# A change to a kernel

A Trainium2 kernel in raw Bass for eight cores. Each change is traced through the code before it is run; then its result is given, and at the end why.

## The inputs

From the reference program:

~~~python
kernel_name = 'mk_seq_postln_d1_jaxref_1024_c6b7c8'
~~~

The reference program's inputs, by name, type and shape, before any split over the cores:

~~~text
L0_attn_x: float32 [8, 2048, 1024]
L0_attn_Wq: float32 [1024, 1024]
L0_attn_bq: float32 [1024]
L0_attn_Wk: float32 [1024, 1024]
L0_attn_bk: float32 [1024]
L0_attn_Wv: float32 [1024, 1024]
L0_attn_bv: float32 [1024]
L0_attn_Wo: float32 [1024, 1024]
L0_attn_bo: float32 [1024]
L0_attn_Wrf: float32 [1, 16, 64, 64]
L0_ffn_base_W: float32 [1024, 1024]
L0_ffn_base_b: float32 [1024]
L0_ffn_disc_mu: float32 [8, 1024]
L0_ffn_disc_sigma: float32 [8, 1024]
L0_ffn_down_W: float32 [8, 1024, 64]
L0_ffn_down_b: float32 [8, 64]
L0_ffn_up_W: float32 [8, 64, 1024]
L0_ffn_up_b: float32 [8, 1024]
L0_ffn_conv_W: float32 [8, 1024, 1024]
L0_ffn_conv_b: float32 [8, 1024]
~~~

## The kernel

This version passes the check below. Parts that the changes do not touch are left out, as marked.

~~~python
from contextlib import ExitStack
import numpy as np
import concourse.bass as bass
import concourse.mybir as mybir
from concourse.bass_utils import run_bass_kernel_spmd
F32 = mybir.dt.float32
BF16 = mybir.dt.bfloat16
AF = mybir.ActivationFunctionType
ALU = mybir.AluOpType
AX = mybir.AxisListType
NCORES = 8
L = 2048
D = 1024
C = 8
LT = 16
# ... lines 16 to 24 left out
Y_MSTAT = 3072
Y_MCOLS = 3312
# ... lines 27 to 46 stand in the diff
        return nc.dram_tensor(name, shape, dt, kind="ExternalInput").ap()
    xT = din("xT", [128, C * L])
    xtok = din("xtok", [L, D])
    xtok_t = xtok.rearrange("(t p) d -> p t d", p=128)
    wq = din("wq", [128, C * D])
# ... lines 52 to 54 left out
    wbase = din("wbase", [128, C * D])
# ... lines 56 to 61 left out
    convb = din("convb", [E, D])
    identb = din("identb", [128, 128])
    negmask = din("negmask", [128, 128])
    onesf = din("onesf", [128, 128], F32)
# ... lines 66 to 72 stand in the diff
        def sb(name, shape, dt=BF16):
            return ctx.enter_context(nc.sbuf_tensor(name, shape, dt))
        def pst(name):
            return ctx.enter_context(nc.psum_tensor(name, [128, 512], F32))
        xt = sb("xt", [128, 16384])
        xr = sb("xr", [128, 16384])
        ekr = sb("ekr", [128, 16384])
        w1 = sb("w1", [128, 8192])
        w2 = sb("w2", [128, 8192])
        w3 = sb("w3", [128, 8192])
        w4 = sb("w4", [128, 8192])
        yt = sb("yt", [128, 8192])
        gt = sb("gt", [128, 8192])
        kring = sb("kring", [128, 3072])
        nring = sb("nring", [128, 1024])
        w0pb = sb("w0pb", [128, C * 128])
        smallsb = sb("smallsb", [128, 152], F32)
        identb_s = sb("identb_s", [128, 128])
        negmask_s = sb("negmask_s", [128, 128])
        onesf_s = sb("onesf_s", [128, 128], F32)
        blk1_s = sb("blk1_s", [128, 128], F32)
        pidx_s = sb("pidx_s", [128, 1], F32)
        eidx_s = sb("eidx_s", [128, 8], F32)
# ... lines 96 to 103 stand in the diff
        expidx = sb("expidx", [128, 1], mybir.dt.uint32)
        bdcol = sb("bdcol", [64, 1], F32)
        lnst = sb("lnst", [128, 80], F32)
        epscol = sb("epscol", [128, 1], F32)
# ... lines 108 to 110 left out
        mstat = yt.bitcast(F32)[:, Y_MSTAT:Y_MSTAT + 240]
        mcols = yt.bitcast(F32)[:, Y_MCOLS:Y_MCOLS + 16]
        lterm = yt.bitcast(F32)[:, Y_LTERM:Y_LTERM + 128]
# ... lines 114 to 122 stand in the diff
            return ctx.enter_context(nc.semaphore(name))
        d_const = sem("d_const")
# ... lines 125 to 129 left out
        d_xr = [sem(f"d_xr{i}") for i in range(4)]
        d_wv = sem("d_wv")
# ... lines 132 to 138 stand in the diff
        d_wct = [sem(f"d_wct{i}") for i in range(4)]
        d_wu = sem("d_wu")
# ... lines 141 to 145 left out
        dcol_mm = sem("dcol_mm")
        z_mm = sem("z_mm")
# ... lines 148 to 157 stand in the diff
        loss_mm = sem("loss_mm")
        m_mm = sem("m_mm")
        base_mm = sem("base_mm")
        h_mm = sem("h_mm")
        out_mm = sem("out_mm")
        k_ev = sem("k_ev")
# ... lines 164 to 170 stand in the diff
        lna = sem("lna")
        rsa = sem("rsa")
# ... lines 173 to 184 left out
        drow_ev = sem("drow_ev")
        dblk_ev = sem("dblk_ev")
# ... lines 187 to 201 stand in the diff
        e_ch = sem("e_ch")
# ... lines 203 to 206 left out
        st_ad = sem("st_ad")
# ... lines 208 to 211 left out
        phn = sem("phn")
# ... lines 213 to 217 left out
        def lnd(i):
# ... lines 219 to 240 stand in the diff
            return e[:, :, c * 128:c * 128 + 128]
# ... lines 242 to 245 left out
        def _(t):
            for i in range(33):
                if i < 32:
                    ltb, c = divmod(i, 8)
# ... lines 250 to 253 left out
                    elif c == 0:
                        t.wait_ge(d_xt[ltb - 1], 16)
                    for kc in range(C):
                        if i == 0 and kc % 2 == 0:
                            t.wait_ge(d_x0[kc // 2], 16)
                        mm = t.matmul(pb[i % 2][:, 0:512],
# ... lines 260 to 262 left out
                    mm.then_inc(k_mm, 1)
# ... lines 264 to 278 left out
            for g in range(16):
# ... lines 280 to 282 left out
                for lt in range(LT):
                    if g == 0 and lt % 4 == 0:
                        t.wait_ge(d_xr[lt // 4], 16)
                    mm = t.matmul(pb[g % 4][:, 0:512],
# ... lines 287 to 289 left out
                mm.then_inc(y_mm, 1)
                if g == 1:
                    t.wait_ge(acc_a, 24)
                    t.wait_ge(d_const, 80)
                    for c in range(C):
                        mm = t.matmul(pb[4][:, c:c + 1], acc[:, c * 128:c * 128 + 128],
                                      onesf_s[:, 0:1], start=True, stop=True)
                    mm.then_inc(dcol_mm, 1)
# ... lines 298 to 301 left out
                if g == 5:
                    t.wait_ge(d_ch, 5)
                    t.wait_ge(d_ident, 16)
                    for c in range(C):
                        t.matmul(pb[6 + c // 4][0:1, (c % 4) * 128:(c % 4) * 128 + 128],
# ... lines 307 to 312 stand in the diff
            t.wait_ge(drow_ev, 1)
            t.wait_ge(y_ev, 16)
            for s in range(C + 1):
                if s < C:
                    if s >= 2:
                        t.wait_ge(nt_ev, s - 1)
                    for kc in range(C):
                        b = kc * 1024 + s * 128
                        t.matmul(pb[s % 2][:, 0:128], w3[:, b:b + 128], yt[:, b:b + 128],
                                 start=(kc == 0), stop=False)
                    t.matmul(pb[s % 2][:, 0:128], kring[0:1, s * 128:s * 128 + 128],
                             kring[0:1, 2048 + s * 128:2176 + s * 128],
                             start=False, stop=True).then_inc(n_mm, 1)
# ... lines 326 to 331 stand in the diff
                        o = pb[2 + 2 * (c % 2) + half][:, 0:512]
                        mm = t.matmul(o, nring[:, c * 128:c * 128 + 128],
                                      w4[:, c * 1024 + half * 512:c * 1024 + half * 512 + 512],
                                      start=True, stop=(c > 0))
                        if c == 0:
                            mm = t.matmul(o, dprow[:],
                                          kring[0:1, 1024 + half * 512:1536 + half * 512],
                                          start=False, stop=True)
                        mm.then_inc(g_mm, 1)
# ... lines 341 to 347 stand in the diff
                t.wait_ge(x2t_ev, lt + 1)
                base(lt, oh, bank, True).then_inc(base_mm, 1)
# ... lines 350 to 391 stand in the diff
                if g in BSTEP:
# ... lines 393 to 460 stand in the diff
            for ltb in range(4):
                if ltb >= 2:
                    t.wait_ge(h_ev, ltb - 1)
                for kc in range(C):
                    mm = t.matmul(pb[6 + ltb % 2][0:64, 0:512],
                                  w3[:, W3_WD + kc * 64:W3_WD + kc * 64 + 64],
# ... lines 467 to 475 stand in the diff
                if kc % 2 == 0:
                    t.wait_ge(d_wct[kc // 2], 16)
                for oh in range(2):
                    mm = t.matmul(pb[6 + oh][0:65, 0:512],
# ... lines 480 to 482 left out
            mm.then_inc(m_mm, 1)
            for i, lt in enumerate(LAST):
                if i >= 4:
                    t.wait_ge(o_ap, i - 3)
                for oh in range(2):
                    bank = pb[2 * (i % 4) + oh]
# ... lines 489 to 503 left out
        def _(a):
            a.preload_act_table_set("natural_log_exp_and_others")
            a.wait_ge(d_const, 80)
            for i in range(33):
                if i < 32:
# ... lines 509 to 511 left out
                    a.activation(kt(i), pb[i % 2][:, 0:512], AF.Identity,
                                 bias=smallsb[:, 8 + i % 8:9 + i % 8], scale=1.0).then_inc(k_ev, 1)
                if i >= 1:
                    n = i - 1
                    a.wait_ge(ek_mm, n + 1)
                    a.activation(ek4(n), pb[2 + n % 2][:].rearrange("p (j f) -> p j f", j=4),
                                 AF.Exp, bias=0.0, scale=1.0).then_inc(ek_ex, 1)
            for g in range(16):
                half, kc = divmod(g, 8)
                a.wait_ge(y_mm, g + 1)
                a.activation(yt[:, kc * 1024 + half * 512:kc * 1024 + half * 512 + 512],
                             pb[g % 4][:, 0:512], AF.Identity, bias=0.0,
                             scale=1.0).then_inc(y_ev, 1)
            for c in range(C):
                a.wait_ge(g_mm, 2 * c + 1)
                a.activation(gt[:, c * 1024:c * 1024 + 512], pb[2 + 2 * (c % 2)][:, 0:512],
# ... lines 528 to 533 stand in the diff
                    a.wait_ge(nma, lt + 1)
                    a.activation(xr[:, lt * 1024:lt * 1024 + 512], zst[lt % 3][:, 0:512],
                                 AF.Identity, bias=ls[:, 16:17], scale=ls[:, 15:16])
# ... lines 537 to 558 stand in the diff
                    a.wait_ge(aga, lt + 1)
                    a.activation(ls[:, 14:15], ls[:, 13:14], AF.Ln, bias=epscol[:],
                                 scale=1.0).then_inc(lna, 1)
# ... lines 562 to 574 stand in the diff
                a.activation(w3[0:64, W3_H + ltb * 512:W3_H + ltb * 512 + 512],
                             pb[6 + ltb % 2][0:64, 0:512], AF.Relu, bias=bdcol[:],
                             scale=1.0).then_inc(h_ev, 1)
            a.wait_ge(m_mm, 1)
            a.activation(w3[0:64, W3_MSEL:W3_MSEL + 512], pb[6][0:64, 0:512], AF.Identity,
                         bias=0.0, scale=1.0)
            a.activation(w3[0:64, W3_MSEL + 512:W3_MSEL + 1024], pb[7][0:64, 0:512],
                         AF.Identity, bias=0.0, scale=1.0).then_inc(m_ev, 1)
            for s in range(LT + 1):
                if s >= 1:
# ... lines 585 to 589 left out
                    for oh in range(2):
                        x = a.activation(zst[i % 3][:, oh * 512:oh * 512 + 512],
                                         pb[2 * (i % 4) + oh][:, 0:512], AF.Identity,
                                         bias=ls[:, 16:17], scale=ls[:, 15:16])
                    x.then_inc(o_ap, 1)
                if s < LT:
                    ls = lns(s)
                    a.wait_ge(agb, s + 1)
                    a.activation(ls[:, 14:15], ls[:, 13:14], AF.Ln, bias=epscol[:],
                                 scale=1.0).then_inc(lnb, 1)
                    a.wait_ge(lnb, s + 1)
                    a.activation(ls[:, 15:16], ls[:, 14:15], AF.Exp, bias=0.0,
                                 scale=-0.5).then_inc(rsb, 1)
        @blk.vector
# ... lines 604 to 609 stand in the diff
                    if i >= 3:
                        v.wait_ge(ek_mm, i - 2)
                    v.tensor_mul(k2(i), kt(i), kt(i)).then_inc(k2_sq, 1)
                if i >= 1:
# ... lines 614 to 617 left out
                    if n < 8:
                        v.tensor_reduce(a_c, ek4(n).rearrange("p j f -> p f j"), AX.X,
                                        ALU.add).then_inc(acc_r, 1)
                    else:
                        v.tensor_reduce(acct[n % 2], ek4(n).rearrange("p j f -> p f j"), AX.X,
                                        ALU.add).then_inc(acc_r, 1)
# ... lines 624 to 628 left out
            v.tensor_copy(dcol[:, 0:8], pb[4][:, 0:8]).then_inc(d_ch, 1)
            v.wait_ge(z_mm, 1)
            v.reciprocal(dcol[:, 8:16], pb[5][:, 0:8]).then_inc(d_ch, 1)
            v.wait_ge(d_ch, 2)
            v.tensor_mul(dcol[:, 16:24], dcol[:, 0:8], dcol[:, 8:16]).then_inc(d_ch, 1)
            v.wait_ge(d_ch, 3)
            v.tensor_scalar(dcol[:, 16:24], dcol[:, 16:24], EPS_ATTN, None,
                            ALU.add).then_inc(d_ch, 1)
            v.wait_ge(d_ch, 4)
            v.tensor_copy(dbf[:, 0:8], dcol[:, 0:8])
            v.tensor_copy(dbf[:, 8:16], dcol[:, 16:24]).then_inc(d_ch, 1)
            v.wait_ge(drow_mm, 1)
            v.tensor_copy(kring[0:1, 2048:2560], pb[6][0:1, 0:512])
# ... lines 642 to 651 stand in the diff
                    if c == 0:
                        v.wait_ge(v_nz, 1)
                    v.wait_ge(n_mm, c + 1)
                    v.tensor_scalar(nring[0:64, c * 128:c * 128 + 64], pb[c % 2][0:64, 0:64],
                                    dcol[0:64, 8 + c:9 + c], None, ALU.mult)
                    v.tensor_scalar(nring[64:128, c * 128 + 64:c * 128 + 128],
                                    pb[c % 2][64:128, 64:128], dcol[64:128, 8 + c:9 + c], None,
                                    ALU.mult).then_inc(nt_ev, 1)
                if s >= 1:
                    c = s - 1
# ... lines 662 to 693 stand in the diff
                if 0 <= lt < LT and odd == 0:
                    ls = lns(lt)
                    v.wait_ge(rsa, lt + 1)
                    v.scalar_tensor_tensor(ls[:, 16:17], ls[:, 12:13], -1.0, ls[:, 15:16],
                                           ALU.mult, ALU.mult).then_inc(nma, 1)
                n = g - S_ADD
                if 0 <= n < 32:
                    lt, half = divmod(n, 2)
                    z = zst[lt % 3][:, half * 512:half * 512 + 512]
                    ls = lns(lt)
                    v.wait_ge(wo_mm, n + 1)
                    if lt >= 3:
                        v.wait_ge(x2_ap, lt - 2)
                    v.tensor_add(z, pb[5 + half][:, 0:512],
                                 xr[:, lt * 1024 + half * 512:lt * 1024 + half * 512 + 512]
                                 ).then_inc(res_ad, 1)
                    v.wait_ge(res_ad, n + 1)
                    v.bn_stats(ls[:, half * 6:half * 6 + 6], z).then_inc(bna, 1)
# ... lines 712 to 757 stand in the diff
            x.then_inc(m_ch, 1)
            m3 = mcols.rearrange("p (c k) -> p c k", c=C)
            v.wait_ge(m_ch, 1)
            v.tensor_mul(mtmp[:, 0:8], m3[:, :, 0], m3[:, :, 0]).then_inc(m_ch, 1)
            v.wait_ge(m_ch, 2)
            v.tensor_add(m3[:, :, 1], m3[:, :, 1], mtmp[:, 0:8]).then_inc(m_ch, 1)
# ... lines 764 to 766 left out
            v.tensor_mul(lt4[:, 1], iv3[:, :, 1, :],
                         m3[:, :, 0:1].to_broadcast([128, C, 8])).then_inc(l_ch, 2)
            v.wait_ge(l_ch, 2)
            v.tensor_reduce(lsum[:, 0:8], lterm.rearrange("p (k e) -> p e k", e=8), AX.X,
# ... lines 771 to 778 stand in the diff
            v.tensor_scalar(pick[:, 8:16], pb[6][:, 0:8], pick[:, 0:1], None,
                            ALU.is_equal).then_inc(e_ch, 1)
            v.wait_ge(e_ch, 2)
            v.scalar_tensor_tensor(pick[:, 16:24], pick[:, 8:16], -8.0, eidx_s[:], ALU.mult,
                                   ALU.add).then_inc(e_ch, 1)
            v.wait_ge(e_ch, 3)
            v.tensor_reduce(pick[:, 24:25], pick[:, 16:24], AX.X, ALU.min).then_inc(e_ch, 1)
# ... lines 786 to 791 left out
            v.tensor_mul(pick[0:64, 8:16], smallsb[0:64, 144:152],
# ... lines 793 to 799 stand in the diff
            v.tensor_add(bb, bb, w3[64:65, W3_CB:W3_CB + 1024]).then_inc(v_cb, 1)
# ... lines 801 to 807 left out
            for s in range(LT + 1):
                if s < LT:
# ... lines 810 to 813 left out
                    if lt < NST:
                        v.tensor_add(b0[:, 0:512], b0[:, 0:512], zf[lt][:, 0:512])
                        v.tensor_add(b1[:, 0:512], b1[:, 0:512],
                                     zf[lt][:, 512:1024]).then_inc(z_ad, 1)
                        z_done += 1
                if s >= 1:
# ... lines 820 to 822 left out
                    v.scalar_tensor_tensor(ls[:, 16:17], ls[:, 12:13], -1.0, ls[:, 15:16],
                                           ALU.mult, ALU.mult).then_inc(nmb, 1)
# ... lines 825 to 835 left out
        def _(sp):
            for dst, ext in ((smallsb, smalls), (onesf_s, onesf), (blk1_s, blk1),
                             (pidx_s, pidx), (eidx_s, eidx)):
                sp.dma_start(dst[:], ext).then_inc(d_const, 16)
# ... lines 840 to 848 left out
        def _(g):
            g.dma_start(w1[:, 0:1024], wk[:, 0:1024]).then_inc(d_wk[0], 16)
# ... lines 851 to 858 left out
            for i in range(1, 4):
                g.dma_start(xt[:, i * 4096:(i + 1) * 4096], xT[:, i * 4096:(i + 1) * 4096]
                            ).then_inc(d_xt[i - 1], 16)
            g.dma_start(identb_s[:], identb).then_inc(d_ident, 16)
# ... lines 863 to 876 stand in the diff
                g.wait_ge(rden, n + 1)
                g.tensor_mul(phi(n), phi(n), rd(n)).then_inc(phn, 1)
            by_row = bass.IndirectOffsetOnAxis(ap=rowidx[:, 0:1], axis=0)
            g.wait_ge(wo_mm, 32)
# ... lines 881 to 892 left out
def _chunkT(wT):
    m = wT.shape[1]
    return np.ascontiguousarray(
        wT.reshape(8, 128, m).transpose(1, 0, 2).reshape(128, 8 * m))
def prep_inputs(inp):
    f32 = np.float32
    Wq = np.asarray(inp["L0_attn_Wq"], f32)
# ... lines 900 to 902 left out
    Wrf = np.asarray(inp["L0_attn_Wrf"], f32)
# ... lines 904 to 910 stand in the diff
    shared["wo"] = _chunkT(Wo.T)
    shared["wbase"] = _chunkT(baseW.T)
# ... lines 913 to 956 left out
    shared["pidx"] = np.arange(128, dtype=f32).reshape(128, 1)
    shared["eidx"] = np.tile(np.arange(8, 16, dtype=f32), (128, 1))
    b1 = np.zeros((128, 128), f32)
# ... lines 960 to 971 stand in the diff
        m["xT"] = np.ascontiguousarray(
            x[b].T.reshape(8, 128, 4, 512).transpose(1, 2, 0, 3).reshape(128, 16384))
        m["xtok"] = np.ascontiguousarray(x[b])
# ... lines 975 to 981 left out
~~~

## The check

Each version is built for the chip and then run in the instruction-level simulator with its race detector on. The run must end, and the outputs must be finite and agree with the reference within bounds. A version can fail by a data race, a semaphore race, a deadlock, NaN or inf, wrong values, a read of memory that it has not written, or a refusal by the build. The simulator fills memory that was never written with NaN and refuses most reads of bytes that still belong to an earlier tile.

## Change 1, to the kernel above

~~~diff
--- before.py
+++ after.py
@@ -27,20 +27,21 @@
 Y_LTERM = 3328
 Y_DISC = 3456
 Y_MTMP = 3648
-S_TOK = 1
-S_FT = 10
-S_DEN = 11
-S_WO = 20
-S_ADD = 21
-S_RS = 22
-S_AP = 23
-S_X2T = 24
+S_EX = 1
+S_T = 2
+S_DEN = 3
+S_LN = 4
+S_WO = 7
+S_ADD = 8
+S_RS = 9
+S_AP = 10
+S_X2T = 11
 NSTEP = S_X2T + 31
-NST = 7
-HELD = (7, 8, 9)
-LAST = [7, 8, 9, 0, 10, 1, 11, 2, 12, 3, 13, 4, 14, 5, 15, 6]
+NST = 6
+HELD = (6, 7, 8)
+LAST = [6, 7, 8, 0, 9, 1, 10, 2, 11, 3, 12, 13, 4, 14, 15, 5]
 PART = (3, 7, 11, 14, 15)
-BSTEP = [33, 37, 42, 44, 45, 47, 49, 50, 52, 53]
+BSTEP = [33, 34, 35, 36, 37, 38, 39, 40]
 def build_program():
     nc = bass.Bass("TRN2", target_bir_lowering=False)
     def din(name, shape, dt=F32):
@@ -66,7 +67,6 @@
     pidx = din("pidx", [128, 1], F32)
     eidx = din("eidx", [128, 8], F32)
     blk1 = din("blk1", [128, 128], F32)
-    indhl = din("indhl", [32, C * 128])
     out = nc.dram_tensor("out", [L, D], F32, kind="ExternalOutput").ap()
     out_t = out.rearrange("(t p) d -> t p d", p=128)
     with ExitStack() as ctx:
@@ -96,8 +96,7 @@
         dcol = sb("dcol", [128, 24], F32)
         dbf = sb("dbf", [128, 16])
         dprow = sb("dprow", [1, 128])
-        mx = sb("mx", [128, 128], F32)
-        mxhl = sb("mxhl", [128, 256])
+        mx = sb("mx", [128, 24], F32)
         lsum = sb("lsum", [128, 16], F32)
         pick = sb("pick", [128, 32], F32)
         rowidx = sb("rowidx", [128, 1], mybir.dt.uint32)
@@ -114,9 +113,13 @@
         discw = yt.bitcast(F32)[:, Y_DISC:Y_DISC + 192]
         mtmp = yt.bitcast(F32)[:, Y_MTMP:Y_MTMP + 64]
         bb = w3.bitcast(F32)[64:65, W3_BB:W3_BB + 1024]
-        zf = [w2.bitcast(F32)[:, i * 1024:(i + 1) * 1024] for i in range(4)]
-        zf += [w4.bitcast(F32)[:, i * 1024:(i + 1) * 1024] for i in range(NST - 4)]
-        wc = ekr[:, 8192:16384]
+        zf = [w4.bitcast(F32)[:, i * 1024:(i + 1) * 1024] for i in range(4)]
+        zf += [ekr.bitcast(F32)[:, 4096 + i * 1024:5120 + i * 1024] for i in range(NST - 4)]
+        wc = ekr[:, 0:8192]
+        brow = ekr[0:64, 8192:9216]
+        btmp = ekr[32:33, 9216:10240]
+        ones33 = ekr[0:64, 10240:10368]
+        bq33 = gt[:, 4096:4624].rearrange("p (k c m) -> p k c m", k=2, c=C)
         pb = [pst(f"pb{i}") for i in range(8)]
         pbb = [p.bitcast(BF16) for p in pb]
         def sem(name):
@@ -132,7 +135,6 @@
         d_wq = sem("d_wq")
         d_wo = sem("d_wo")
         d_rows = sem("d_rows")
-        d_ind = sem("d_ind")
         d_wbase = sem("d_wbase")
         d_bb = sem("d_bb")
         d_wd = sem("d_wd")
@@ -148,10 +150,10 @@
         drow_mm = sem("drow_mm")
         n_mm = sem("n_mm")
         g_mm = sem("g_mm")
-        q_mm = sem("q_mm")
+        a_mm = sem("a_mm")
+        b_mm = sem("b_mm")
         s_mm = sem("s_mm")
-        mxt_mm = sem("mxt_mm")
-        st_mm = sem("st_mm")
+        t_mm = sem("t_mm")
         den_mm = sem("den_mm")
         wo_mm = sem("wo_mm")
         x2t_mm = sem("x2t_mm")
@@ -164,7 +166,8 @@
         ek_ex = sem("ek_ex")
         y_ev = sem("y_ev")
         g_eva = sem("g_eva")
-        q_ev = sem("q_ev")
+        t_ev = sem("t_ev")
+        x2t_ev = sem("x2t_ev")
         eq_ex = sem("eq_ex")
         den_ln = sem("den_ln")
         rden = sem("rden")
@@ -187,15 +190,17 @@
         nt_ev = sem("nt_ev")
         g_evv = sem("g_evv")
         v_disc = sem("v_disc")
+        b_col = sem("b_col")
+        a_ev = sem("a_ev")
+        b_z = sem("b_z")
+        b_hi = sem("b_hi")
+        b_ev = sem("b_ev")
         mx_rd = sem("mx_rd")
-        mx_hi = sem("mx_hi")
-        mx_lo = sem("mx_lo")
-        shf_ev = sem("shf_ev")
+        sub_ad = sem("sub_ad")
         res_ad = sem("res_ad")
         bna = sem("bna")
         aga = sem("aga")
         nma = sem("nma")
-        x2t_ev = sem("x2t_ev")
         mst_bn = sem("mst_bn")
         m_ch = sem("m_ch")
         l_ch = sem("l_ch")
@@ -219,22 +224,19 @@
             return kring.bitcast(F32)[:, (i % 2) * 512:(i % 2) * 512 + 512]
         def rd(i):
             return kring[:, 2048 + (i % 2) * 512:2560 + (i % 2) * 512]
-        def shf(ltb):
-            return nring[0:32, (ltb % 2) * 512:(ltb % 2) * 512 + 512]
-        def qt(i):
-            return ekr[:, (i % 12) * 512:(i % 12) * 512 + 512]
         def phi(i):
-            return ekr[:, 6144 + (i % 18) * 512:6656 + (i % 18) * 512]
+            return ekr[:, (i % 8) * 512:(i % 8) * 512 + 512]
+        def eqr(i):
+            return ekr[:, 4096 + (i % 3) * 512:4608 + (i % 3) * 512]
+        def subr(i):
+            return ekr.bitcast(F32)[:, 2816 + (i % 2) * 512:3328 + (i % 2) * 512]
         def dblk(c):
-            return ekr[:, 15360 + c * 128:15488 + c * 128]
+            return nring[:, c * 128:c * 128 + 128]
         def w0(c):
             return w0pb[:, c * 128:c * 128 + 128]
         def x2t(lt, kc):
             b = (lt // 4) * 4096 + kc * 512 + (lt % 4) * 128
             return xt[:, b:b + 128]
-        def mxpart(ltb, part):
-            m = mxhl[:, (ltb % 2) * 128:(ltb % 2) * 128 + 128]
-            return m.rearrange("p (j x) -> p j x", j=4)[:, :, part * 16:part * 16 + 16]
         def ek4(i):
             ltb, c = divmod(i, 8)
             e = ekr[:, ltb * 4096:ltb * 4096 + 4096].rearrange("p (j f) -> p j f", j=4)
@@ -307,6 +309,26 @@
                                  dbf[:, c:c + 1], identb_s[:], start=True, stop=True)
                     t.matmul(pb[4][0:1, 128:256], dbf[:, 8:9], identb_s[:], start=True,
                              stop=True).then_inc(drow_mm, 1)
+                if g >= 8:
+                    for i in (2 * g - 16, 2 * g - 15):
+                        qk, qh = divmod(i, 2)
+                        if i == 0:
+                            t.wait_ge(d_wq, 16)
+                            t.wait_ge(drow_ev, 1)
+                        if i >= 2:
+                            t.wait_ge(a_ev, i - 1)
+                        for j in range(4):
+                            wb = (qh * 4 + j) * 1024 + qk * 128
+                            mm = t.matmul(pb[6 + i % 2][:, j * 128:j * 128 + 128],
+                                          w2[:, wb:wb + 128], w0(qh * 4 + j), start=True,
+                                          stop=True)
+                        mm.then_inc(a_mm, 1)
+            t.wait_ge(b_col, 4)
+            for c in range(C):
+                o = pb[4 + c // 4][0:33, (c % 4) * 128:(c % 4) * 128 + 128]
+                t.matmul(o, bq33[:, 0, c, :], w0(c), start=True, stop=False)
+                mm = t.matmul(o, bq33[:, 1, c, :], w0(c), start=False, stop=True)
+            mm.then_inc(b_mm, 1)
             t.wait_ge(d_wv, 16)
             t.wait_ge(d_wo, 16)
             t.wait_ge(d_rows, 16)
@@ -326,6 +348,8 @@
                 if s >= 1:
                     c = s - 1
                     t.wait_ge(nt_ev, c + 1)
+                    if c == 1:
+                        t.wait_ge(b_ev, 1)
                     for half in range(2):
                         if c >= 2:
                             t.wait_ge((g_eva, g_evv)[half], c - 1)
@@ -341,7 +365,7 @@
             def base(lt, oh, bank, alone):
                 for kc in range(C):
                     wb = kc * 1024 + oh * 512
-                    mm = t.matmul(bank[:, 0:512], x2t(lt, kc), w1[:, wb:wb + 512],
+                    mm = t.matmul(bank[:, 0:512], x2t(lt, kc), w2[:, wb:wb + 512],
                                   start=(kc == 0), stop=(alone and kc == C - 1))
                 return mm
             def base_aside(lt, oh, bank):
@@ -350,42 +374,42 @@
             for g in range(NSTEP):
                 n = g
                 if n < 32:
-                    ltb, c = divmod(n, 8)
+                    lt, half = divmod(n, 2)
                     if n == 0:
-                        t.wait_ge(d_wq, 16)
+                        t.wait_ge(a_ev, 16)
                         t.wait_ge(nt_ev, 8)
+                    if n == 2:
+                        t.wait_ge(g_eva, 8)
+                    if n >= 3:
+                        t.wait_ge(sub_ad, n - 2)
+                    for kc in range(C):
+                        wb = kc * 1024 + half * 512
+                        t.matmul(pb[n % 3][:, 0:512], x2t(lt, kc), w1[:, wb:wb + 512],
+                                 start=(kc == 0), stop=False)
+                    t.matmul(pb[n % 3][:, 0:512], ones33[0:33, :],
+                             brow[0:33, half * 512:half * 512 + 512], start=False,
+                             stop=True).then_inc(s_mm, 1)
+                n = g - S_T
+                if 0 <= n < 32:
+                    t.wait_ge(eq_ex, n + 1)
+                    if n == 0:
+                        t.wait_ge(g_evv, 8)
                     if n >= 2:
-                        t.wait_ge(q_ev, n - 1)
-                    for kc in range(C):
-                        wb = kc * 1024 + c * 128
-                        xb = ltb * 4096 + kc * 512
-                        mm = t.matmul(pb[n % 2][:, 0:512], w2[:, wb:wb + 128],
-                                      xt[:, xb:xb + 512], start=(kc == 0), stop=(kc == C - 1))
-                    mm.then_inc(q_mm, 1)
-                n = g - S_TOK
-                if 0 <= n < 32:
-                    t.wait_ge(q_ev, n + 1)
-                    if n == 0:
-                        t.wait_ge(g_eva, 8)
-                        t.wait_ge(g_evv, 8)
-                    if n >= 1:
-                        t.wait_ge(mx_rd, n)
+                        t.wait_ge(t_ev, n - 1)
                     for j in range(4):
-                        mm = t.matmul(pb[2][:, j * 128:j * 128 + 128],
-                                      qt(n)[:, j * 128:j * 128 + 128], w0(n % 8), start=True,
-                                      stop=True)
-                    mm.then_inc(s_mm, 1)
+                        b = (n % 2) * 512 + j * 128
+                        mm = t.transpose(pbb[3][:, b:b + 128], eqr(n)[:, j * 128:j * 128 + 128],
+                                         identb_s[:])
+                    mm.then_inc(t_mm, 1)
                 n = g - S_WO
                 if 0 <= n < 32:
                     lt, half = divmod(n, 2)
-                    if n % 8 == 0:
-                        t.wait_ge(phn, n + 8)
+                    t.wait_ge(phn, 2 * lt + 2)
                     if n >= 2:
                         t.wait_ge(res_ad, n - 1)
                     for c in range(C):
                         mm = t.matmul(pb[5 + half][:, 0:512],
-                                      phi((lt // 4) * 8 + c)[:, (lt % 4) * 128:
-                                                             (lt % 4) * 128 + 128],
+                                      phi(2 * lt + c // 4)[:, (c % 4) * 128:(c % 4) * 128 + 128],
                                       gt[:, c * 1024 + half * 512:c * 1024 + half * 512 + 512],
                                       start=(c == 0), stop=(c == C - 1))
                     mm.then_inc(wo_mm, 1)
@@ -393,68 +417,50 @@
                     i = BSTEP.index(g)
                     if i == 0:
                         t.wait_ge(d_wbase, 16)
-                        t.wait_ge(q_ev, 32)
+                        t.wait_ge(sub_ad, 32)
                     if i >= 2:
                         t.wait_ge(st_ad, i - 1)
                     base_aside(i // 2, i % 2, pb[i % 2])
-                if g % 8 == 1 and 9 <= g <= 33:
-                    ltb = (g - 9) // 8
-                    t.wait_ge(mx_lo, ltb + 1)
-                    if g > S_X2T:
-                        t.wait_ge(x2t_ev, (g - S_X2T - 1) // 2 + 1)
-                    for j in range(4):
-                        b = (ltb % 2) * 128 + j * 32
-                        mm = t.transpose(pbb[7][0:32, j * 128:j * 128 + 128], mxhl[:, b:b + 32],
-                                         identb_s[:])
-                    mm.then_inc(mxt_mm, 1)
                 n = g - S_DEN
                 if 0 <= n < 32:
                     if n == 0:
                         t.wait_ge(dblk_ev, 1)
-                    t.wait_ge(eq_ex, n + 1)
+                    t.wait_ge(t_ev, n + 1)
                     if n >= 1:
                         t.wait_ge(den_ln, n)
-                    t.matmul(pb[4][:, 0:512], dblk(n % 8), phi(n), start=True,
-                             stop=True).then_inc(den_mm, 1)
-                n = g - S_FT
-                if 0 <= n < 32:
-                    ltb, c = divmod(n, 8)
-                    if n == 0:
-                        t.wait_ge(d_ind, 16)
-                    if c == 0:
-                        t.wait_ge(shf_ev, ltb + 1)
-                    if n >= 1:
-                        t.wait_ge(eq_ex, n)
-                    t.matmul(pb[3][:, 0:512], w0(c), qt(n), start=True, stop=False)
-                    t.matmul(pb[3][:, 0:512], w3[0:32, c * 128:c * 128 + 128], shf(ltb),
-                             start=False, stop=True).then_inc(st_mm, 1)
+                    for j in range(4):
+                        mm = t.matmul(pb[4][:, j * 128:j * 128 + 128], dblk((n % 2) * 4 + j),
+                                      phi(n)[:, j * 128:j * 128 + 128], start=True, stop=True)
+                    mm.then_inc(den_mm, 1)
                 if g == NSTEP - 1:
-                    t.wait_ge(mx_rd, 32)
-                    base_aside(5, 0, pb[2])
+                    base_aside(4, 0, pb[2])
                 if g >= S_X2T and (g - S_X2T) % 2 == 0:
                     lt = (g - S_X2T) // 2
                     t.wait_ge(x2_ap, lt + 1)
                     if lt >= 1:
                         t.wait_ge(x2t_ev, lt)
-                    t.wait_ge(shf_ev, min(4, (g - 1) // 8))
                     for c in range(C):
                         mm = t.transpose(pbb[7][:, c * 128:c * 128 + 128],
                                          xr[:, lt * 1024 + c * 128:lt * 1024 + c * 128 + 128],
                                          identb_s[:])
                     mm.then_inc(x2t_mm, 1)
-            t.wait_ge(eq_ex, 32)
-            base_aside(5, 1, pb[3])
+            def held(i, oh):
+                base(HELD[i], oh, pb[2 * i + oh], False)
+            t.wait_ge(t_ev, 32)
+            base_aside(4, 1, pb[3])
             t.wait_ge(den_ln, 32)
-            base_aside(6, 0, pb[4])
+            base_aside(5, 0, pb[4])
             t.wait_ge(res_ad, 32)
+            base_aside(5, 1, pb[5])
+            t.wait_ge(st_ad, 8)
+            held(0, 0)
             t.wait_ge(l_ch, 4)
             t.matmul(pb[6][:, 0:8], onesf_s[:], lsum[:, 0:8], start=True,
                      stop=True).then_inc(loss_mm, 1)
-            base_aside(6, 1, pb[5])
-            for i, n_st in ((0, 10), (1, 12)):
-                t.wait_ge(st_ad, n_st)
-                for oh in range(2):
-                    base(HELD[i], oh, pb[2 * i + oh], False)
+            held(0, 1)
+            t.wait_ge(st_ad, 10)
+            held(1, 0)
+            held(1, 1)
             t.wait_ge(d_wd, 16)
             t.wait_ge(e_ch, 2)
             t.wait_ge(x2t_ev, 16)
@@ -467,9 +473,9 @@
                                   xt[:, ltb * 4096 + kc * 512:ltb * 4096 + kc * 512 + 512],
                                   start=(kc == 0), stop=(kc == C - 1))
                 mm.then_inc(h_mm, 1)
-            t.wait_ge(st_ad, 14)
-            for oh in range(2):
-                base(HELD[2], oh, pb[4 + oh], False)
+            t.wait_ge(st_ad, 12)
+            held(2, 0)
+            held(2, 1)
             t.wait_ge(d_wu, 16)
             t.wait_ge(h_ev, 4)
             for kc in range(C):
@@ -528,6 +534,21 @@
                              AF.Identity, bias=0.0, scale=1.0).then_inc(g_eva, 1)
             a.wait_ge(v_eps, 1)
             for g in range(NSTEP):
+                n = g - S_LN
+                if 0 <= n < 32:
+                    a.wait_ge(den_mm, n + 1)
+                    a.activation(lnd(n), pb[4][:, 0:512], AF.Ln, bias=0.0,
+                                 scale=1.0).then_inc(den_ln, 1)
+                    a.wait_ge(den_ln, n + 1)
+                    if n >= 2:
+                        a.wait_ge(phn, n - 1)
+                    a.activation(rd(n), lnd(n), AF.Exp, bias=0.0, scale=-1.0).then_inc(rden, 1)
+                n = g - S_EX
+                if 0 <= n < 32:
+                    a.wait_ge(sub_ad, n + 1)
+                    if n >= 3:
+                        a.wait_ge(t_mm, n - 2)
+                    a.activation(eqr(n), subr(n), AF.Exp, bias=0.0, scale=1.0).then_inc(eq_ex, 1)
                 lt, odd = divmod(g - S_AP, 2)
                 if 0 <= lt < LT and odd == 0:
                     ls = lns(lt)
@@ -537,22 +558,13 @@
                     a.activation(xr[:, lt * 1024 + 512:lt * 1024 + 1024],
                                  zst[lt % 3][:, 512:1024], AF.Identity, bias=ls[:, 16:17],
                                  scale=ls[:, 15:16]).then_inc(x2_ap, 1)
-                n = g
-                if n < 32:
-                    a.wait_ge(q_mm, n + 1)
-                    if n >= 12:
-                        a.wait_ge(st_mm, n - 11)
-                    a.activation(qt(n), pb[n % 2][:, 0:512], AF.Identity,
-                                 bias=smallsb[:, n % 8:n % 8 + 1], scale=1.0).then_inc(q_ev, 1)
-                n = g - S_DEN
+                n = g - S_T
                 if 0 <= n < 32:
-                    a.wait_ge(den_mm, n + 1)
-                    a.activation(lnd(n), pb[4][:, 0:512], AF.Ln, bias=0.0,
-                                 scale=1.0).then_inc(den_ln, 1)
-                    a.wait_ge(den_ln, n + 1)
-                    if n >= 2:
-                        a.wait_ge(phn, n - 1)
-                    a.activation(rd(n), lnd(n), AF.Exp, bias=0.0, scale=-1.0).then_inc(rden, 1)
+                    a.wait_ge(t_mm, n + 1)
+                    if n >= 8:
+                        a.wait_ge(wo_mm, (n - 8) // 2 * 2 + 2)
+                    a.activation(phi(n), pbb[3][:, (n % 2) * 512:(n % 2) * 512 + 512],
+                                 AF.Identity, bias=0.0, scale=1.0).then_inc(t_ev, 1)
                 lt, odd = divmod(g - S_RS, 2)
                 if 0 <= lt < LT and odd == 0:
                     ls = lns(lt)
@@ -562,13 +574,14 @@
                     a.wait_ge(lna, lt + 1)
                     a.activation(ls[:, 15:16], ls[:, 14:15], AF.Exp, bias=0.0,
                                  scale=-0.5).then_inc(rsa, 1)
-                n = g - S_FT
-                if 0 <= n < 32:
-                    a.wait_ge(st_mm, n + 1)
-                    if n >= 18:
-                        a.wait_ge(wo_mm, (n - 18) // 8 * 8 + 8)
-                    a.activation(phi(n), pb[3][:, 0:512], AF.Exp, bias=0.0,
-                                 scale=1.0).then_inc(eq_ex, 1)
+                lt, odd = divmod(g - S_X2T, 2)
+                if 0 <= lt < LT and odd == 0:
+                    a.wait_ge(x2t_mm, lt + 1)
+                    a.activation(
+                        xt[:, (lt // 4) * 4096:(lt // 4) * 4096 + 4096].rearrange(
+                            "p (c l) -> p c l", c=C)[:, :, (lt % 4) * 128:(lt % 4) * 128 + 128],
+                        pbb[7][:].rearrange("p (c l) -> p c l", c=C), AF.Identity, bias=0.0,
+                        scale=1.0).then_inc(x2t_ev, 1)
             a.wait_ge(v_bd, 3)
             for ltb in range(4):
                 a.wait_ge(h_mm, ltb + 1)
@@ -604,6 +617,14 @@
         def _(v):
             v.memset(epscol[:], EPS_LN).then_inc(v_eps, 1)
             v.memset(nring[:], 0.0).then_inc(v_nz, 1)
+            v.memset(gt[:, 4096:4624], 0.0).then_inc(b_col, 1)
+            v.wait_ge(d_const, 80)
+            v.wait_ge(b_col, 1)
+            v.tensor_copy(bq33[:, 0, :, 0], smallsb[:, 0:8]).then_inc(b_col, 1)
+            v.tensor_copy(bq33[:, 0, :, 32], smallsb[:, 0:8])
+            v.wait_ge(b_col, 2)
+            v.tensor_sub(bq33[:, 1, :, 0], smallsb[:, 0:8], bq33[:, 0, :, 0]).then_inc(b_col, 1)
+            v.tensor_sub(bq33[:, 1, :, 32], smallsb[:, 0:8], bq33[:, 0, :, 0]).then_inc(b_col, 1)
             for i in range(33):
                 if i < 32:
                     v.wait_ge(k_ev, i + 1)
@@ -642,10 +663,23 @@
             v.tensor_copy(kring[0:1, 2560:3072], pb[7][0:1, 0:512])
             v.tensor_scalar(dprow[:], pb[4][0:1, 128:256], 0.5, None,
                             ALU.mult).then_inc(drow_ev, 1)
+            for i in range(16):
+                v.wait_ge(a_mm, i + 1)
+                v.tensor_copy(w1[:, i * 512:i * 512 + 512], pb[6 + i % 2][:, 0:512]).then_inc(a_ev, 1)
             v.wait_ge(y_mm, 16)
-            for c in range(C):
-                x = v.tensor_scalar(dblk(c), blk1_s[:], dcol[:, 16 + c:17 + c], None, ALU.mult)
-            x.then_inc(dblk_ev, 1)
+            v.memset(brow, 0.0)
+            v.memset(ones33, 1.0).then_inc(b_z, 1)
+            v.wait_ge(b_mm, 1)
+            v.wait_ge(b_z, 1)
+            for half in range(2):
+                v.tensor_copy(brow[0:1, half * 512:half * 512 + 512], pb[4 + half][0:1, 0:512])
+                x = v.tensor_copy(btmp[:, half * 512:half * 512 + 512], pb[4 + half][32:33, 0:512])
+            x.then_inc(b_hi, 1)
+            v.wait_ge(b_hi, 1)
+            for half in range(2):
+                x = v.tensor_sub(brow[32:33, half * 512:half * 512 + 512], pb[4 + half][32:33, 0:512],
+                                 btmp[:, half * 512:half * 512 + 512])
+            x.then_inc(b_ev, 1)
             for s in range(C + 1):
                 if s < C:
                     c = s
@@ -662,32 +696,43 @@
                     v.wait_ge(g_mm, 2 * c + 2)
                     v.tensor_copy(gt[:, c * 1024 + 512:c * 1024 + 1024],
                                   pb[3 + 2 * (c % 2)][:, 0:512]).then_inc(g_evv, 1)
-            v.wait_ge(d_const, 80)
+            v.wait_ge(g_mm, 16)
+            for c in range(C):
+                x = v.tensor_scalar(dblk(c), blk1_s[:], dcol[:, 16 + c:17 + c], None, ALU.mult)
+            x.then_inc(dblk_ev, 1)
+            def loss_weights():
+                v.wait_ge(d_const, 80)
+                mu3 = smallsb[:, 16:80].rearrange("p (c e) -> p c e", c=C)
+                sg3 = smallsb[:, 80:144].rearrange("p (c e) -> p c e", c=C)
+                mi3 = mtmp.rearrange("p (c e) -> p c e", c=C)
+                v.tensor_mul(iv3[:, :, 0, :], sg3, sg3).then_inc(v_disc, 1)
+                v.wait_ge(v_disc, 1)
+                v.reciprocal(iv3[:, :, 0, :], iv3[:, :, 0, :]).then_inc(v_disc, 1)
+                v.wait_ge(v_disc, 2)
+                v.tensor_mul(mi3, mu3, iv3[:, :, 0, :]).then_inc(v_disc, 1)
+                v.wait_ge(v_disc, 3)
+                v.tensor_mul(iv3[:, :, 2, :], mu3, mi3).then_inc(v_disc, 1)
+                v.tensor_scalar(iv3[:, :, 1, :], mi3, -2.0 / 1024.0, None, ALU.mult)
+                v.wait_ge(v_disc, 4)
+                v.tensor_scalar(iv3[:, :, 0, :], iv3[:, :, 0, :], 1.0 / 1024.0, None, ALU.mult)
+                v.tensor_reduce(lsum[:, 8:16], iv3[:, :, 2, :].rearrange("p c e -> p e c"), AX.X,
+                                ALU.add).then_inc(v_disc, 1)
+                v.wait_ge(v_disc, 5)
+                v.tensor_scalar(lsum[:, 8:16], lsum[:, 8:16], 1.0 / 1024.0, None,
+                                ALU.mult).then_inc(v_disc, 1)
             iv3 = discw.rearrange("p (c k e) -> p c k e", c=C, k=3)
-            mu3 = smallsb[:, 16:80].rearrange("p (c e) -> p c e", c=C)
-            sg3 = smallsb[:, 80:144].rearrange("p (c e) -> p c e", c=C)
-            mi3 = mtmp.rearrange("p (c e) -> p c e", c=C)
-            v.tensor_mul(iv3[:, :, 0, :], sg3, sg3).then_inc(v_disc, 1)
-            v.wait_ge(v_disc, 1)
-            v.reciprocal(iv3[:, :, 0, :], iv3[:, :, 0, :]).then_inc(v_disc, 1)
-            v.wait_ge(v_disc, 2)
-            v.tensor_mul(mi3, mu3, iv3[:, :, 0, :]).then_inc(v_disc, 1)
-            v.wait_ge(v_disc, 3)
-            v.tensor_mul(iv3[:, :, 2, :], mu3, mi3).then_inc(v_disc, 1)
-            v.tensor_scalar(iv3[:, :, 1, :], mi3, -2.0 / 1024.0, None, ALU.mult)
-            v.wait_ge(v_disc, 4)
-            v.tensor_scalar(iv3[:, :, 0, :], iv3[:, :, 0, :], 1.0 / 1024.0, None, ALU.mult)
-            v.tensor_reduce(lsum[:, 8:16], iv3[:, :, 2, :].rearrange("p c e -> p e c"), AX.X,
-                            ALU.add).then_inc(v_disc, 1)
-            v.wait_ge(v_disc, 5)
-            v.tensor_scalar(lsum[:, 8:16], lsum[:, 8:16], 1.0 / 1024.0, None,
-                            ALU.mult).then_inc(v_disc, 1)
             def half_aside(i, b):
                 lt, oh = divmod(i, 2)
                 v.wait_ge(base_mm, i + 1)
                 v.tensor_add(zf[lt][:, oh * 512:oh * 512 + 512], pb[b][:, 0:512],
                              xr[:, lt * 1024 + oh * 512:lt * 1024 + oh * 512 + 512]
                              ).then_inc(st_ad, 1)
+            def moment(c, q):
+                lo = PART[q - 1] + 1 if q else 0
+                b = (lo // 4) * 4096 + c * 512 + (lo % 4) * 128
+                v.wait_ge(x2t_ev, PART[q] + 1)
+                v.bn_stats(mstat[:, c * 30 + q * 6:c * 30 + q * 6 + 6],
+                           xt[:, b:b + (PART[q] + 1 - lo) * 128]).then_inc(mst_bn, 1)
             pending = []
             for g in range(NSTEP):
                 lt, odd = divmod(g - S_AP, 2)
@@ -712,46 +757,31 @@
                     if half == 1:
                         v.wait_ge(bna, n + 1)
                         v.bn_aggr(ls[:, 12:14], ls[:, 0:12]).then_inc(aga, 1)
-                n = g - S_TOK
-                if 0 <= n < 32:
-                    ltb, c = divmod(n, 8)
-                    m = mx[:, (ltb % 2) * 64:(ltb % 2) * 64 + 64]
-                    m4 = m.rearrange("p (j c h) -> p j c h", j=4, c=C)
+                n = g
+                if n < 32:
+                    m = mx[:, (n % 3) * 8:(n % 3) * 8 + 8]
+                    s3 = pb[n % 3][:].rearrange("p (h f) -> p h f", h=8)
                     v.wait_ge(s_mm, n + 1)
-                    v.tensor_reduce(m4[:, :, c, :],
-                                    pb[2][:].rearrange("p (j h f) -> p j h f", j=4, h=2), AX.X,
-                                    ALU.max, negate=True).then_inc(mx_rd, 1)
-                    if c == 7:
-                        m3 = m.rearrange("p (j x) -> p j x", j=4)
-                        v.wait_ge(mx_rd, n + 1)
-                        if ltb >= 2:
-                            v.wait_ge(mxt_mm, ltb - 1)
-                        v.tensor_copy(mxpart(ltb, 0), m3).then_inc(mx_hi, 1)
-                        v.wait_ge(mx_hi, ltb + 1)
-                        v.tensor_sub(mxpart(ltb, 1), m3, mxpart(ltb, 0)).then_inc(mx_lo, 1)
-                if g % 8 == 1 and 9 <= g <= 33:
-                    ltb = (g - 9) // 8
-                    v.wait_ge(mxt_mm, ltb + 1)
-                    v.tensor_copy(shf(ltb), pbb[7][0:32, 0:512]).then_inc(shf_ev, 1)
-                lt, odd = divmod(g - S_X2T, 2)
+                    v.tensor_reduce(m, s3, AX.X, ALU.max, negate=True).then_inc(mx_rd, 1)
+                    v.wait_ge(mx_rd, n + 1)
+                    if n >= 2:
+                        v.wait_ge(eq_ex, n - 1)
+                    v.tensor_add(subr(n).rearrange("p (h f) -> p h f", h=8), s3,
+                                 m.unsqueeze(2).to_broadcast([128, 8, 64])).then_inc(sub_ad, 1)
+                if g == 2:
+                    loss_weights()
+                lt, odd = divmod(g - S_X2T - 1, 2)
                 if 0 <= lt < LT and odd == 0:
-                    v.wait_ge(x2t_mm, lt + 1)
-                    v.tensor_copy(
-                        xt[:, (lt // 4) * 4096:(lt // 4) * 4096 + 4096].rearrange(
-                            "p (c l) -> p c l", c=C)[:, :, (lt % 4) * 128:(lt % 4) * 128 + 128],
-                        pbb[7][:].rearrange("p (c l) -> p c l", c=C)).then_inc(x2t_ev, 1)
                     if lt in PART:
                         pending.extend((c, PART.index(lt)) for c in range(C))
-                n = len(pending) if g >= NSTEP - 2 else 1
+                n = len(pending) if g >= NSTEP - 1 else 1
                 for c, q in pending[:n]:
-                    lo = PART[q - 1] + 1 if q else 0
-                    b = (lo // 4) * 4096 + c * 512 + (lo % 4) * 128
-                    v.wait_ge(x2t_ev, PART[q] + 1)
-                    v.bn_stats(mstat[:, c * 30 + q * 6:c * 30 + q * 6 + 6],
-                               xt[:, b:b + (PART[q] + 1 - lo) * 128]).then_inc(mst_bn, 1)
+                    moment(c, q)
                 del pending[:n]
-                if g - 1 in BSTEP and g < NSTEP - 1:
+                if g - 1 in BSTEP:
                     half_aside(BSTEP.index(g - 1), BSTEP.index(g - 1) % 2)
+            for c in range(C):
+                moment(c, len(PART) - 1)
             v.wait_ge(mst_bn, 40)
             for c in range(C):
                 x = v.bn_aggr(mcols[:, c * 2:c * 2 + 2], mstat[:, c * 30:c * 30 + 30])
@@ -771,8 +801,8 @@
                             ALU.add).then_inc(l_ch, 1)
             v.wait_ge(l_ch, 3)
             v.tensor_add(lsum[:, 0:8], lsum[:, 0:8], lsum[:, 8:16]).then_inc(l_ch, 1)
-            half_aside(9, 1)
-            half_aside(10, 2)
+            half_aside(8, 2)
+            half_aside(9, 3)
             v.wait_ge(loss_mm, 1)
             v.tensor_reduce(pick[:, 0:1], pb[6][:, 0:8], AX.X, ALU.min).then_inc(e_ch, 1)
             v.wait_ge(e_ch, 1)
@@ -793,7 +823,7 @@
                          pick[0:64, 0:8]).then_inc(v_bd, 1)
             v.wait_ge(v_bd, 2)
             v.tensor_reduce(bdcol[:], pick[0:64, 8:16], AX.X, ALU.add).then_inc(v_bd, 1)
-            for i, b in ((11, 3), (12, 4), (13, 5)):
+            for i, b in ((10, 4), (11, 5)):
                 half_aside(i, b)
             v.wait_ge(d_cb, 16)
             v.wait_ge(d_bb, 16)
@@ -863,14 +893,14 @@
             for i in range(4):
                 g.dma_start(xr[:, i * 4096:(i + 1) * 4096].rearrange("p (t d) -> p t d", t=4),
                             xtok_t[:, i * 4:(i + 1) * 4, :]).then_inc(d_xr[i], 16)
+            g.dma_start(w2[:], wq).then_inc(d_wq, 16)
             g.dma_start(w3[:], wv).then_inc(d_wv, 16)
             g.dma_start(w4[:], wo).then_inc(d_wo, 16)
-            g.dma_start(w2[:], wq).then_inc(d_wq, 16)
             g.wait_ge(ek_mm, 32)
             g.dma_start(kring[0:1, 0:2048], rows3[0:1, 0:2048]).then_inc(d_rows, 16)
-            g.dma_start(w1[:], wbase).then_inc(d_wbase, 16)
+            g.wait_ge(a_mm, 16)
+            g.dma_start(w2[:], wbase).then_inc(d_wbase, 16)
             g.wait_ge(n_mm, 8)
-            g.dma_start(w3[0:32, 0:1024], indhl).then_inc(d_ind, 16)
             g.memset(w3[64:65, W3_H:W3_H + 2048], 1.0).then_inc(g_hone, 1)
             g.wait_ge(g_hone, 1)
             for n in range(32):
@@ -904,7 +934,8 @@
     baseW = np.asarray(inp["L0_ffn_base_W"], f32)
     x = np.asarray(inp["L0_attn_x"], f32)
     shared = {}
-    shared["wq"] = _chunkT(Wq.T)
+    shared["wq"] = np.ascontiguousarray(
+        Wq.reshape(8, 128, 1024).transpose(1, 0, 2).reshape(128, 8192))
     shared["wk"] = np.ascontiguousarray(
         Wk.T.reshape(8, 128, 8, 128).transpose(1, 2, 0, 3).reshape(128, 8192))
     shared["wv"] = _chunkT(Wv.T)
@@ -960,12 +991,6 @@
     b1[0:64, 0:64] = 1.0
     b1[64:128, 64:128] = 1.0
     shared["blk1"] = b1
-    ind = np.zeros((32, 8, 128), f32)
-    for c in range(8):
-        for h in range(2):
-            ind[2 * c + h, c, h * 64:h * 64 + 64] = 1.0
-            ind[16 + 2 * c + h, c, h * 64:h * 64 + 64] = 1.0
-    shared["indhl"] = ind.reshape(32, 1024)
     in_maps = []
     for b in range(NCORES):
         m = dict(shared)
~~~

### Trace

**Step 1. Hunks in order.**
- Constants: new S_* offsets, NSTEP = 42, NST = 6, HELD, LAST, BSTEP with 8 entries.
- `indhl` and `mxhl` go; `mx` shrinks to 24 columns.
- `zf` moves to w4 and ekr 8192:12288, `wc` to ekr 0:8192. New views: `brow`, `btmp`, `ones33` (ekr), `bq33` (gt 4096:4624).
- Semaphores: a_mm, b_mm, t_mm, t_ev, b_*, a_ev and sub_ad come; the q, st, mxt and shf ones go.
- Rings: `phi` 8 slots, `eqr` 3, `subr` 2; `dblk` moves to nring.
- PE: A = Wq·w0 in pb[6],[7]; bias rows in pb[4],[5]; scores in pb[0..2]; transposes in bank 3; tail reordered.
- ACT: step order, Exp to `eqr`, eviction of bank 3, x2t eviction.
- DVE: bq33, w1 copies, brow, max and subtract, loss_weights, moments.
- GpSimd: DMA order, wbase into w2. Host: wq layout.

**Step 2. bq33.** 2·8·33 = 528 columns fit. b_col runs memset 1, copy 2, two subs 4, and PE waits for 4. The untagged copy to column 32 precedes the subs on the strict-FIFO DVE. ACT overwrites gt 4096 at c = 4, after g_mm for that c; PE passed `t.wait_ge(b_ev, 1)` at c = 1, and b_ev follows b_mm. Earlier occupants of gt are in omitted lines.

**Step 3. A in w1.** For i, the column is qk·1024 + (qh·4+j)·128, with lhsT `w2[:, wb:wb+128]`, wb = (qh·4+j)·1024 + qk·128. The new wq layout puts output rows on partitions, so A[in, feature] is right. Banks 6 and 7 held drow; `t.wait_ge(drow_ev, 1)` closes that. At i = 2 the wait is a_ev 1, at i = 15 a_ev 14: the bank's previous user has been read. wk in w1 was last read by K matmuls, earlier on PE. wbase overwrites w2 only after `g.wait_ge(a_mm, 16)`.

**Step 4. Bias rows.** Banks 4 and 5 are free after drow_ev and d_ch 5. Each column group completes its two matmuls before the next start flag, so the bit clearing does no harm. `brow` is zeroed after y_mm 16, when ek is dead. Row 0 gets the high part, row 32 the remainder through `btmp` on partition 32; b_z and b_hi order these. The K = 33 operands `ones33[0:33]` and `brow[0:33]` are fully written.

**Step 5. Scores.** s_mm n writes pb[n%3]. At n = 3 the wait is sub_ad 1, at 31 sub_ad 29: slot n-3 has been read. Bank 2 waits for g_eva 8 at n = 2. `subr(n)` waits for eq_ex n-1, so n-2 is consumed; `eqr(n)` waits for t_mm n-2, so n-3 is transposed. Can `mx` be overwritten early? The eq_ex wait at add n-1 implies that add n-3 finished. The views end at bf16 column 7680, below brow.

**Step 6. Bank 3.** PE writes `pbb[3][:, b:b + 128]` with b = (n%2)·512 + j·128. A bf16 view of 1024 columns is 2 KiB, so both halves lie in one bank, on all four quadrants. PE waits for eq_ex n+1 and, from n = 2, t_ev n-1. ACT reads `pbb[3][:, (n % 2) * 512:...]` after t_mm n+1.

Can PE write half n while ACT reads half n-1? ACT at step n+1 issues Exp n first (eq_ex n+1) and only then eviction n-1 (t_ev n).
- n = 1: PE waits for eq_ex 2 and no t_ev. ACT at step 2 releases eq_ex 2, then evicts half 0. PE writes half 1 meanwhile.
- n = 16: PE needs eq_ex 17 and t_ev 15; the eviction of 15 makes t_ev 16.
- n = 31: eq_ex 32 and t_ev 30, with the eviction of 30 giving t_ev 31.

Does another earlier PE wait supply t_ev n? The score matmul in PE step n+2 waits for sub_ad n. DEN in step n+1 waits for t_ev n-1. `t.wait_ge(t_ev, n + 1)` for DEN in step n+2 stands after the transposes. Nothing orders the pair. The bytes are disjoint, but the Trainium skill's PSUM page says that a TensorE write and a ScalarE read of one bank and quadrant collide even at disjoint columns, and must be guarded by bank, not by address. This is an unordered bank conflict.

**Step 7. phi, den, wo.** phi(n) from n = 8 waits for wo_mm (n-8)//2·2+2: n = 8 gives 2, n = 31 gives 24, both halves of the old lt. dblk((n%2)·4+j) matches chunk half·4+j, and phi(2lt + c//4) matches in WO. nring is overwritten after `v.wait_ge(g_mm, 16)`.

**Step 8. Cycles.** LN at ACT step g needs den g-4, PE step g-1, which needs eviction g-4 from ACT step g-2. WO n at PE step n+7 needs phn from LN n+1 at latest, ACT step n+5. The AP, RS and X2T chain is nma at V step 10+2lt, rsa at 9+2lt, x2t at 11+2lt; each looks back. No deadlock appears.

**Step 9. Tail.** base_mm counts 8, then 9 to 12 in banks 2 to 5; half_aside 8 to 11 use those banks. held 0 waits for st_ad 8, held 1 for 10, held 2 for 12. Moments are 32 + 8 = 40. LAST lists all sixteen once. zf in w4 follows g_mm 16; zf[4] over brow follows sub_ad 32. The `wc` load is in omitted lines.

**Step 10. Forecast.** The only fault found is the half-bank double buffering of bank 3: ACT's read of one half is unordered with PE's write of the other on every trip from n = 1. Values, slots and cycles otherwise hold. What remains uncertain is whether the detector judges PSUM by bank or only by bytes; judged by bank, a data race is expected first.

Verdict before the run: it fails with a data race (chance of passing: 40 in 100).

### Result

The version failed with a data race.

~~~text
PsumBankConflict: PSUM bank conflict (core 0): Activation READ(pb3) and the earlier PE WRITE(pb3) both use PSUM bank 3, partitions 0-31, and nothing orders them: the earlier instruction is PE instruction #1000 and engine Activation is only synchronized with PE instructions through #987.
Prior Instruction I-1231 :  PE Matmult out=[dt.bfloat16@pb3_set+896:[[1024, 128], [1, 128]]] in=[dt.bfloat16@identb_s_set:[[128, 128], [1, 128]], dt.bfloat16@ekr_set+4992:[[16384, 128], [1, 128]]] start_tensor_calc=True stop_tensor_calc=True is_transpose=True tile_size=(128, 128) tile_position=(0, 0)  update:S[t_mm]++1
Current Instruction I-2986 : ACT Activation out=[dt.bfloat16@ekr_set:[[16384, 128], [1, 512]]] in=[dt.bfloat16@pb3_set:[[1024, 128], [1, 512]], 0, 1, 0] func=ActivationFunctionType.Identity  update:S[t_ev]++1
~~~

## Trying a fix

Step 6 found this. The write `pb3_set+896` from `ekr_set+4992` fits j = 3 of transpose n = 1; the read into phi(0) fits eviction 0. `t.wait_ge(t_ev, n - 1)` frees only the same half. Both use bank 3, so transpose n must wait for t_ev n.

~~~diff
--- before.py
+++ after.py
@@ -395,6 +395,6 @@
                     if n == 0:
                         t.wait_ge(g_evv, 8)
-                    if n >= 2:
-                        t.wait_ge(t_ev, n - 1)
+                    if n >= 1:
+                        t.wait_ge(t_ev, n)
                     for j in range(4):
                         b = (n % 2) * 512 + j * 128
~~~

Eviction n-1 now ends before transpose n starts, and eviction n already waits for t_mm n+1, so bank 3 has one user at a time. The new risk is a cycle: PE step g needs the eviction in ACT step g-1, whose transpose, subtract, den and wo inputs come from PE steps up to g-1. None of those waits looks forward. Later accesses hidden by this stop, above all in the left-out tail lines, carry the remaining doubt. Chance of passing: 80 in 100.

The patched version passed the check.

The pass confirms that `t_ev` n closes the bank 3 conflict and opens no cycle; the patched version was not run on a chip. It cures the fault by real order, and gives up the overlap of transpose n with eviction n-1, which the two halves offered. Placing the eviction before the Exp in each ACT step, so that `eq_ex` n+1 follows it, is another place to mend, not run.

## Why change 1 failed

The deciding rule comes from the check's message and the Trainium skill's PSUM page: two engines must be ordered per bank and quadrant, even at disjoint bytes. Before the change one tile held all of bank 3, and its PE writer waited for the latest ACT read through `t.wait_ge(eq_ex, n)`.

A chip is exposed too: the skill measured TensorE writes against ScalarE reads at disjoint columns raising the collision, with readers mostly getting wrong data.

The trace in hindsight. The forecast of the trace was right. Step 6 decided it: same bank, `t_ev` n-1 one eviction short, and no other PE wait supplying `t_ev` n; its trips n = 1, 16 and 31 recount correctly.

Step 8 is false in "each looks back": RS waits for `aga` from DVE step 9+2lt, AP for `nma` from 10+2lt and X2T for `x2t_mm` from PE step 11+2lt, all the same step as the waiter. Order within the step, not an earlier step, is what keeps them free of a cycle.

Step 10's doubt is settled: the checker judges by bank. The `wc` load in step 9 and gt's earlier occupants in step 2 rest on left-out lines. The patched version passed, so no second fault lay behind the first in the check.

To carry over. When any two of PE, ACT and DVE use the same quadrants of one PSUM bank, check that each access is ordered against the other engine's accesses to that whole bank, reads included. In a ring packed as two halves of a bank on the same quadrants, the writer must be ordered against another engine's reader of the other half too, not only against the last reader of its own bytes.
